# A change to a kernel

A Trainium2 kernel in Tile for eight cores. Each change is traced through the code before it is run; then its result is given, and at the end why.

## The inputs

From the reference program:

~~~python
kernel_name = 'mk_sandwich_d1_jaxref_r4_e679bc'
_drawn_inputs = setup_float32
def setup_float32(seed: int=0):
    np.random.seed(seed)
    _w = jnp.asarray
    def _L0_attn_setup():
        import jax, jax.numpy as jnp
        import numpy as np
        HIDDEN = 512
        N_HEADS = 16
        HEAD_DIM = HIDDEN // N_HEADS
        BATCH = 2
        SEQ = 512
        key = jax.random.key(0)
        ks = jax.random.split(key, 9)
        std = HIDDEN ** (-0.5)
        inp = {'hidden_states': jax.random.normal(ks[0], (BATCH, SEQ, HIDDEN), dtype=jnp.float32), 'q_w': jax.random.normal(ks[1], (HIDDEN, HIDDEN), dtype=jnp.float32) * std, 'k_w': jax.random.normal(ks[2], (HIDDEN, HIDDEN), dtype=jnp.float32) * std, 'v_w': jax.random.normal(ks[3], (HIDDEN, HIDDEN), dtype=jnp.float32) * std, 'o_w': jax.random.normal(ks[4], (HIDDEN, HIDDEN), dtype=jnp.float32) * std, 'q_b': jnp.zeros((HIDDEN,), dtype=jnp.float32), 'k_b': jnp.zeros((HIDDEN,), dtype=jnp.float32), 'v_b': jnp.zeros((HIDDEN,), dtype=jnp.float32), 'o_b': jnp.zeros((HIDDEN,), dtype=jnp.float32)}
        return inp
    _L0_attn_in = _L0_attn_setup()
    def _L0_ffn_setup():
        import jax, jax.numpy as jnp
        import numpy as np
        HIDDEN = 512
        INTER = 2048
        BATCH, LOCAL_SEQ = (2, 1024)
        key = jax.random.key(0)
        k1, k2, k3 = jax.random.split(key, 3)
        h_shard = jax.random.normal(k1, (BATCH, LOCAL_SEQ, HIDDEN), dtype=jnp.float32)
        w_gate_up = jax.random.normal(k2, (2 * INTER, HIDDEN), dtype=jnp.float32) * 0.02
        w_down = jax.random.normal(k3, (HIDDEN, INTER), dtype=jnp.float32) * 0.02
        return {'h_shard': h_shard, 'w_gate_up': w_gate_up, 'w_down': w_down}
    _L0_ffn_in = _L0_ffn_setup()
    _d = {'L0_attn_hidden_states': _L0_attn_in['hidden_states'], 'L0_attn_q_w': _L0_attn_in['q_w'], 'L0_attn_k_w': _L0_attn_in['k_w'], 'L0_attn_v_w': _L0_attn_in['v_w'], 'L0_attn_o_w': _L0_attn_in['o_w'], 'L0_attn_q_b': _L0_attn_in['q_b'], 'L0_attn_k_b': _L0_attn_in['k_b'], 'L0_attn_v_b': _L0_attn_in['v_b'], 'L0_attn_o_b': _L0_attn_in['o_b'], 'L0_ffn_w_gate_up': _L0_ffn_in['w_gate_up'], 'L0_ffn_w_down': _L0_ffn_in['w_down']}
    _x0 = _d['L0_attn_hidden_states']
    _d['L0_attn_hidden_states'] = jax.random.normal(jax.random.fold_in(jax.random.key(0), 1), (2, 1024, 512), dtype=_x0.dtype)
    del _x0
    return _d
def setup_float32(seed=0):
    import zlib
    import numpy as np
    out = dict(_drawn_inputs(seed))
    spreads = {'L0_attn_q_b': (0.0, 0.1),
     'L0_attn_k_b': (0.0, 0.1),
     'L0_attn_v_b': (0.0, 0.1),
     'L0_attn_o_b': (0.0, 0.1)}
    factors = {}
    for name, (base, spread) in spreads.items():
        noise = np.random.default_rng([zlib.crc32(name.encode()), seed]).standard_normal(out[name].shape)
        drawn = base * np.exp(spread * noise) if base else spread * noise
        out[name] = jnp.asarray(drawn.astype(out[name].dtype))
    for name, factor in factors.items():
        out[name] = (out[name] * factor).astype(out[name].dtype)
    return out
def setup_inputs():
    return {k: jnp.asarray(v).astype(jnp.bfloat16) for k, v in setup_float32(0).items()}
~~~

## The kernel

This version passes the check below.

~~~python
from concourse import mybir, bass
from concourse.libnrt import PhysicalAddress, get_dma_mask_from_physical, logical_to_physical_core_id
ET = mybir.EngineType
ALU = mybir.AluOpType
AF = mybir.ActivationFunctionType
BF = mybir.dt.bfloat16
F32 = mybir.dt.float32
EPS = 1e-5
SCALE = 1.0 / (32.0 ** 0.5)
GROUPS = [list(range(8))]
def input_shard_spec():
    r8 = ("core_a", "core_b", "hbm")
    j4 = ("core_b", "hbm")
    return {
        "L0_attn_hidden_states": ("core_a", None, None),
        "L0_attn_q_w": (j4, None),
        "L0_attn_k_w": (j4, None),
        "L0_attn_v_w": (j4, None),
        "L0_attn_q_b": (j4,),
        "L0_attn_k_b": (j4,),
        "L0_attn_v_b": (j4,),
        "L0_attn_o_w": (r8, None),
        "L0_ffn_w_gate_up": (r8, None),
        "L0_ffn_w_down": (None, r8),
    }
def peer_of(arm, rank):
    base = arm.logical - arm.logical % 8
    ph = logical_to_physical_core_id(base + rank, node_id_4=arm.node_id_4, trn_type="TRN2")
    return ph, PhysicalAddress.from_phys(ph)
def kernel(tc, ins, outs):
    nc = tc.nc
    x_in = ins["L0_attn_hidden_states"]
    out = outs[0]
    with (
        tc.sbuf_pool(name="const", bufs=1) as cp,
        tc.sbuf_pool(name="work", bufs=2) as wp,
        tc.sbuf_pool(name="pp", bufs=16) as ppool,
        tc.psum_pool(name="big", bufs=4) as big,
        tc.psum_pool(name="acc", bufs=1) as accp,
        tc.manual_schedule(),
    ):
        xt = cp.tile([128, 8, 512], BF, name="xt")
        xown = cp.tile([128, 2, 512], BF, name="xown")
        wq_raw = cp.tile([128, 3, 512], BF, name="wq_raw")
        o_raw = cp.tile([64, 512], BF, name="o_raw")
        gu_raw = cp.tile([128, 4, 512], BF, name="gu_raw")
        d_raw = cp.tile([128, 4, 256], BF, name="d_raw")
        qb = cp.tile([128, 1], BF, name="qb")
        kb = cp.tile([128, 1], BF, name="kb")
        qb32 = cp.tile([128, 1], F32, name="qb32")
        kb32 = cp.tile([128, 1], F32, name="kb32")
        vb = cp.tile([128, 128], BF, name="vb")
        ob = cp.tile([1, 512], BF, name="ob")
        ident = cp.tile([128, 128], BF, name="ident")
        trim = cp.tile([128, 128], BF, name="trim")
        ones = cp.tile([128, 128], BF, name="ones")
        onesj = cp.tile([128, 4, 32], BF, name="onesj")
        sel = cp.tile([128, 4, 4, 32], BF, name="sel")
        mhalf = cp.tile([128, 4], F32, name="mhalf")
        wqkvT = cp.tile([128, 3, 4, 128], BF, name="wqkvT")
        wa_snd = cp.tile([128, 256 + 1024], BF, name="wa_snd")
        wa = cp.tile([128, 8, 256 + 1024], BF, name="wa")
        wb_snd = cp.tile([128, 1024], BF, name="wb_snd")
        wbf = cp.tile([128, 8, 1024], BF, name="wbf")
        d_snd = cp.tile([128, 1024], BF, name="d_snd")
        wdf = cp.tile([128, 8, 1024], BF, name="wdf")
        o_snd = wa_snd[:, :256].rearrange("p (h c) -> p h c", h=4)
        wo = wa[:, :, :256].rearrange("p r (h c) -> p r h c", h=4)
        wgu = [w.rearrange("p r (q h c) -> p q r h c", q=2, h=4) for w in (wa[:, :, 256:], wbf[:])]
        wd = wdf[:].rearrange("p r (b h) -> p r b h", b=2)
        xnT = [cp.tile([128, 4, 4, 128], BF, name=f"xnT{t}") for t in range(2)]
        qT = [cp.tile([128, 512], BF, name=f"qT{t}") for t in range(2)]
        kT = [cp.tile([128, 512], BF, name=f"kT{t}") for t in range(2)]
        vv = [cp.tile([128, 4, 128], BF, name=f"vv{t}") for t in range(2)]
        at_snd = [cp.tile([128, 4, 128], BF, name=f"at_snd{t}") for t in range(2)]
        at_rcv = [cp.tile([128, 4, 128], BF, name=f"at_rcv{t}") for t in range(2)]
        fin = [[cp.tile([128, 256], BF, name=f"fin{t}{c}") for c in range(2)] for t in range(2)]
        fall = [[cp.tile([128, 8, 256], BF, name=f"fall{t}{c}") for c in range(2)] for t in range(2)]
        xv = x_in[0].rearrange("(n p) f -> p n f", p=128)
        guv = ins["L0_ffn_w_gate_up"].rearrange("(a p) h -> p a h", p=128)
        for n in range(4):
            nc.sync.dma_start(out=xt[:, n], in_=xv[:, n])
        for n in (0, 1):
            nc.sync.dma_start(out=wq_raw[:, n, :], in_=ins[f"L0_attn_{'qkv'[n]}_w"][:, :])
        nc.sync.dma_start(out=gu_raw[:, 0:2], in_=guv[:, 0:2])
        nc.sync.dma_start(out=o_raw[:], in_=ins["L0_attn_o_w"][:, :])
        nc.sync.dma_start(out=qb[:], in_=ins["L0_attn_q_b"].rearrange("(p o) -> p o", o=1))
        nc.sync.dma_start(out=kb[:], in_=ins["L0_attn_k_b"].rearrange("(p o) -> p o", o=1))
        nc.sync.dma_start(out=wq_raw[:, 2, :], in_=ins["L0_attn_v_w"][:, :])
        for n in (4, 6):
            nc.sync.dma_start(out=xt[:, n : n + 2], in_=xv[:, n : n + 2])
        nc.sync.dma_start(out=vb[:], in_=ins["L0_attn_v_b"].rearrange("(o f) -> o f", o=1).to_broadcast([128, 128]))
        nc.sync.dma_start(out=gu_raw[:, 2:4], in_=guv[:, 2:4])
        nc.sync.dma_start(out=d_raw[:], in_=ins["L0_ffn_w_down"].rearrange("(a p) i -> p a i", p=128))
        nc.sync.dma_start(out=ob[:], in_=ins["L0_attn_o_b"].rearrange("(o f) -> o f", o=1))
        pid = nc.sync.partition_id()
        xo = x_in[0].rearrange("(t k p) f -> k p t f", t=2, k=4, p=128)
        nc.sync.dma_start(out=xown[:], in_=xo[bass.ds(pid % 4, 1)].rearrange("k p t f -> p (k t) f"))
        nc.vector.memset(ones[:], 1.0)
        nc.vector.memset(mhalf[:], -0.5)
        nc.scalar.preload_act_table_set("exp_and_others")
        nc.gpsimd.memset(ident[:], 0.0)
        nc.gpsimd.affine_select(out=ident[:], in_=ident[:], compare_op=ALU.not_equal, fill=1.0, base=0, pattern=[[-1, 128]], channel_multiplier=1)
        nc.gpsimd.memset(trim[:], 1.0)
        nc.gpsimd.affine_select(out=trim[:], in_=trim[:], compare_op=ALU.is_ge, fill=0.0, base=0, pattern=[[1, 128]], channel_multiplier=-1)
        nc.gpsimd.memset(sel[:], 0.0)
        nc.gpsimd.affine_select(out=sel[:], in_=sel[:], compare_op=ALU.not_equal, fill=1.0, base=0, pattern=[[-1, 4], [-32, 4], [0, 32]], channel_multiplier=1)
        nc.gpsimd.memset(onesj[:], 0.0)
        for j in range(4):
            nc.gpsimd.memset(onesj[:].rearrange("p j (a b) -> p j a b", b=4)[:, j, :, j], 1.0)
        def warm_up(tile, n):
            for _ in range(n):
                nc.tensor.matmul(tile, ones[:], ones[:].unsqueeze(1).to_broadcast([128, 4, 128]), start=True, stop=True)
        def stats(src, tag):
            st = wp.tile([128, 6], F32, name=f"st_{tag}")
            mv = wp.tile([128, 2], F32, name=f"mv_{tag}")
            rs = wp.tile([128, 1], F32, name=f"rs_{tag}")
            ve = wp.tile([128, 1], F32, name=f"ve_{tag}")
            nc.vector.bn_stats(st[:], src)
            nc.vector.bn_aggr(mv[:], st[:])
            nc.vector.tensor_scalar(ve[:], mv[:, 1:2], EPS, None, ALU.add)
            nc.gpsimd.tensor_tensor(rs[:], ve[:], mhalf[:, 0:1], ALU.pow)
            return mv, rs
        def transposes(srcs, width, tag="big"):
            pt = (big if tag == "big" else accp).tile([128, 8, 128], BF, name="pt", tag=tag)
            for i, s in enumerate(srcs):
                nc.tensor.transpose(pt[:, i, :width], s, ident[: s.shape[0], : s.shape[0]])
            return pt[:, : len(srcs), :width]
        def exchange_attention(cc, t, sem):
            for arm in tc.SwitchCoreId([ET.Pool], n=128):
                r = arm.logical % 8
                tr = []
                for k in range(4):
                    _, pa = peer_of(arm, r // 4 * 4 + k)
                    tr.append(bass.RemoteDMATransfer(
                        dma_engine_mask=0xF << (4 * k), srcs=[at_snd[t][:, k]],
                        dsts=[bass.Dst(at_rcv[t][:, r % 4], rid=pa.rid, pnc=pa.pnc, write_sem=sem.sem)]))
                cc.remote_dma_fused(tr)
            cc.wait_inc(sem, 16, acquire=[at_rcv[t][:]])
        def to_rank0(cc, t, sems):
            for arm in tc.SwitchCoreId([ET.Pool], n=128):
                r = arm.logical % 8
                ph, pa = peer_of(arm, 0)
                mask = get_dma_mask_from_physical(int(arm) % 128, ph)
                for c in range(2):
                    cc.remote_dma_fused([bass.RemoteDMATransfer(
                        dma_engine_mask=mask, srcs=[fin[t][c][:]],
                        dsts=[bass.Dst(fall[t][c][:, r], rid=pa.rid, pnc=pa.pnc, write_sem=sems[c % len(sems)].sem)])])
                if r == 0:
                    n = sum(get_dma_mask_from_physical(peer_of(arm, q)[0], ph).bit_count() for q in range(8))
                    if len(sems) == 1:
                        cc.wait_inc(sems[0], 2 * n, acquire=[fall[t][0][:], fall[t][1][:]])
                    else:
                        for c in range(2):
                            cc.wait_inc(sems[c], n, acquire=[fall[t][c][:]])
        st0 = cp.tile([128, 8, 6], F32, name="st0")
        mv0 = cp.tile([128, 8, 2], F32, name="mv0")
        ve0 = cp.tile([128, 8], F32, name="ve0")
        rs0 = cp.tile([128, 8], F32, name="rs0")
        junk = cp.tile([128, 512], BF, name="junk")
        sums = cp.tile([128, 2, 2], F32, name="sums")
        msq = cp.tile([128, 2], F32, name="msq")
        xns = cp.tile([128, 8, 512], BF, name="xns")
        with tc.collective(replica_groups=GROUPS, shared_outs=[t[:] for t in (wa, wbf, wdf, *at_rcv, *fall[0], *fall[1])], sems=8) as cc:
            s_wa, s_at0, s_wb, s_wd, s_at1, *s_out = cc.sems
            wt = big.tile([128, 512], F32, name="wt", tag="big")
            warm_up(wt[:], 11)
            def ln0_sums(t):
                n = 4 * t + 3
                nc.scalar.activation(junk[:], xt[:, n, :], AF.Identity, accum_out=sums[:, 0, t : t + 1])
                nc.scalar.activation(junk[:], xt[:, n, :], AF.Square, accum_out=sums[:, 1, t : t + 1])
            def ln0_stats(n):
                nc.vector.bn_stats(st0[:, n, :], xt[:, n, :])
                nc.vector.bn_aggr(mv0[:, n, :], st0[:, n, :])
            def ln0_eps(a, b):
                nc.vector.tensor_scalar(ve0[:, a:b], mv0[:, a:b, 1], EPS, None, ALU.add)
            def ln0_small(t):
                n = 4 * t + 3
                nc.vector.tensor_scalar(mv0[:, n, 0:1], sums[:, 0, t : t + 1], 1.0 / 512, None, ALU.mult)
                nc.vector.tensor_tensor(msq[:, t : t + 1], mv0[:, n, 0:1], mv0[:, n, 0:1], ALU.mult)
                nc.vector.tensor_scalar(ve0[:, n : n + 1], sums[:, 1, t : t + 1], 1.0 / 512, EPS, ALU.mult, ALU.add)
                nc.vector.tensor_tensor(ve0[:, n : n + 1], ve0[:, n : n + 1], msq[:, t : t + 1], ALU.subtract)
            def ln0_pow(a, b):
                nc.gpsimd.tensor_tensor(rs0[:, a:b], ve0[:, a:b], mhalf[:, : b - a], ALU.pow)
            def ln0_apply(n):
                nc.vector.tensor_scalar(xns[:, n, :], xt[:, n, :], mv0[:, n, 0:1], rs0[:, n : n + 1], ALU.subtract, ALU.mult)
            def ln0_turn(n, tag, copy):
                pt = transposes([xns[:, n + j, 128 * i : 128 * i + 128] for j in range(2) for i in range(4)], 128, tag)
                copy(xnT[n // 4][:, n % 4 : n % 4 + 2].rearrange("p j h f -> p (j h) f"), pt)
            def attn_weight(i, tag, copy):
                copy(wqkvT[:, i], transposes([wq_raw[:, i, 128 * h : 128 * h + 128] for h in range(4)], 128, tag))
            def gate_up_weight(g, tag, copy):
                pt = transposes([gu_raw[:, 2 * g + q, 128 * h : 128 * h + 128] for q in range(2) for h in range(4)], 128, tag)
                copy((wb_snd[:] if g else wa_snd[:, 256:]).rearrange("p (q c) -> p q c", c=128), pt)
            def down_weight(tag):
                pt = transposes([d_raw[:, a, 128 * b : 128 * b + 128] for b in range(2) for a in range(4)], 128, tag)
                nc.vector.tensor_copy(d_snd[:].rearrange("p (a f) -> p a f", f=128), pt)
            def proj(i, t, tag, engine):
                pq = accp.tile([128, 512], F32, name=f"pq{i}", tag=tag)
                for h in range(4):
                    nc.tensor.matmul(pq[:], wqkvT[:, i, h, :], xnT[t][:, :, h, :], start=h == 0, stop=h == 3)
                dst, bias = ((qT, qb32), (kT, kb32))[i]
                if engine is nc.scalar:
                    nc.scalar.activation(dst[t][:], pq[:], AF.Identity, bias=bias[:])
                else:
                    nc.vector.tensor_scalar(dst[t][:], pq[:], bias[:], None, ALU.add)
            pvs = {}
            def val(t, js):
                if 0 in js:
                    pvs[t] = accp.tile([128, 4, 128], F32, name="pv", tag="po1")
                for j in js:
                    for h in range(4):
                        nc.tensor.matmul(pvs[t][:, j, :], xnT[t][:, j, h, :], wqkvT[:, 2, h, :], start=h == 0, stop=h == 3)
            def val_out(t):
                nc.vector.tensor_tensor(vv[t][:], pvs[t][:], vb[:].unsqueeze(1).to_broadcast([128, 4, 128]), ALU.add)
            steps = [(0, kts) for kts in ([0], [1], [2, 3])] + [(1, kts) for kts in ([0], [1], [2], [3], [4], [5], [6, 7])]
            accs = {}
            probs = {}
            def spans(step):
                t, kts = steps[step]
                at = 0
                for kt in kts:
                    j0 = max(0, kt - 4 * t)
                    w = 512 - 128 * j0
                    yield kt, j0, at, w
                    at += w
            def score(step, h):
                t, kts = steps[step]
                sc = big.tile([128, 512], F32, name="sc", tag="big")
                for kt, j0, at, w in spans(step):
                    nc.tensor.matmul(sc[:, at : at + w], kT[kt // 4][32 * h : 32 * h + 32, 128 * (kt % 4) : 128 * (kt % 4) + 128],
                                     qT[t][32 * h : 32 * h + 32, 128 * j0 :], start=True, stop=True)
                pt = ppool.tile([128, 512], BF, name="P")
                nc.scalar.activation(pt[:, : at + w], sc[:, : at + w], AF.Exp, scale=SCALE)
                probs[step, h] = pt
            def masks(step):
                t, kts = steps[step]
                for h in range(4):
                    for kt, j0, at, w in spans(step):
                        if kt >= 4 * t:
                            p = probs[step, h][:, at : at + 128]
                            if t:
                                nc.vector.tensor_tensor(p, p, trim[:], ALU.mult)
                            else:
                                nc.gpsimd.affine_select(out=p, in_=p, compare_op=ALU.is_ge, fill=0.0, base=0, pattern=[[1, 128]], channel_multiplier=-1)
            def values(step):
                t, kts = steps[step]
                if kts[0] == 0:
                    accs[t] = (accp.tile([128, 512], F32, name="po", tag=f"po{t}"), accp.tile([128, 128], F32, name="ps", tag=f"ps{t}"))
                po, ps = accs[t]
                for kt, j0, at, w in spans(step):
                    for h in range(4):
                        nc.tensor.matmul(po[32 * h : 32 * h + 32, 128 * j0 :], vv[kt // 4][:, kt % 4, 32 * h : 32 * h + 32], probs[step, h][:, at : at + w],
                                         start=kt == 0, stop=kt == 4 * t + 3)
            def row_sums(step):
                t, kts = steps[step]
                po, ps = accs[t]
                for kt, j0, at, w in spans(step):
                    for j in range(j0, 4):
                        for h in range(4):
                            nc.tensor.matmul(ps[32 * h : 32 * h + 32, :], onesj[:, j, :], probs[step, h][:, at + 128 * (j - j0) : at + 128 * (j - j0) + 128],
                                             start=kt == 0 and j == 0, stop=kt == 4 * t + 3 and j == 3)
            def attend(step, *between):
                for h in range(4):
                    score(step, h)
                    if h < len(between):
                        between[h]()
                masks(step)
            def skip():
                pass
            def pv(step):
                return lambda: values(step)
            def sums_of(step):
                return lambda: row_sums(step)
            def normalize(t):
                po, ps = accs[t]
                rec = wp.tile([128, 128], BF, name="rec")
                pc = wp.tile([128, 512], F32, name="pc")
                nc.scalar.copy(pc[:], po[:])
                with nc.allow_low_precision("probabilities are bf16"):
                    nc.vector.reciprocal(rec[:], ps[:])
                rb = big.tile([128, 4, 128], F32, name="rb", tag="big")
                for j in range(4):
                    nc.tensor.matmul(rb[:, j, :], sel[:, j].rearrange("p h d -> p (h d)"), rec[:], start=True, stop=True)
                nc.vector.tensor_tensor(at_snd[t][:].rearrange("p j f -> p (j f)"), pc[:], rb[:].rearrange("p j f -> p (j f)"), ALU.mult)
            mvx = cp.tile([128, 2, 2], F32, name="mvx")
            vxe = cp.tile([128, 2], F32, name="vxe")
            def own_stats():
                for t in range(2):
                    st = wp.tile([128, 6], F32, name="st_x")
                    nc.vector.bn_stats(st[:], xown[:, t, :])
                    nc.vector.bn_aggr(mvx[:, t, :], st[:])
                nc.vector.tensor_scalar(vxe[:], mvx[:, :, 1], EPS, None, ALU.add)
            def post_steps(t):
                po = accp.tile([128, 512], F32, name="pop", tag=f"po{t}")
                nc.tensor.matmul(po[:], ones[0:1, :], ob[:], start=True, stop=False)
                yield
                for k in range(4):
                    nc.tensor.matmul(po[:], at_rcv[t][:, k, :], wo[:, :, k, :], start=False, stop=k == 3)
                mv1, rs1 = stats(po[:], "b")
                cj = wp.tile([128, 512], F32, name="cj")
                cov = wp.tile([128, 1], F32, name="cov")
                nc.vector.scalar_tensor_tensor(cj[:], po[:], mv1[:, 0:1], xown[:, t, :], ALU.subtract, ALU.mult, accum_out=cov[:])
                nc.vector.tensor_scalar(cov[:], cov[:], 2.0 / 512, None, ALU.mult)
                yield
                ve = wp.tile([128, 1], F32, name="ve_c")
                rs2 = wp.tile([128, 1], F32, name="rs_c")
                nc.vector.scalar_tensor_tensor(ve[:], mv1[:, 1:2], rs1[:], cov[:], ALU.mult, ALU.add)
                nc.vector.scalar_tensor_tensor(ve[:], ve[:], rs1[:], vxe[:, t : t + 1], ALU.mult, ALU.add)
                nc.gpsimd.tensor_tensor(rs2[:], ve[:], mhalf[:, 0:1], ALU.pow)
                xr = wp.tile([128, 512], F32, name="xr")
                nc.vector.scalar_tensor_tensor(xr[:], po[:], rs1[:], xown[:, t, :], ALU.mult, ALU.add)
                c1 = wp.tile([128, 1], F32, name="c1")
                m2 = wp.tile([128, 1], F32, name="m2")
                nc.vector.tensor_tensor(c1[:], mv1[:, 0:1], rs1[:], ALU.mult)
                nc.vector.tensor_tensor(m2[:], c1[:], mvx[:, t, 0:1], ALU.add)
                yield
                xn = wp.tile([128, 512], BF, name="xn2")
                nc.vector.tensor_scalar(xn[:], xr[:], m2[:], rs2[:], ALU.subtract, ALU.mult)
                yield
                xn2T = wp.tile([128, 4, 128], BF, name="xn2T")
                pt = transposes([xn[:, 128 * i : 128 * i + 128] for i in range(4)], 128, f"ps{t}")
                nc.vector.tensor_copy(xn2T[:], pt)
                x1 = wp.tile([128, 512], F32, name="x1")
                nc.gpsimd.tensor_scalar(x1[:], xr[:], c1[:], None, ALU.subtract)
                yield x1, xn2T
            acts = {}
            def gate_up(t, xn2T, p):
                if p == 0:
                    acts[t] = wp.tile([128, 4, 4, 128], BF, name="act")
                gu = []
                for u in range(2):
                    pg = big.tile([128, 4, 128], F32, name="pg", tag="big")
                    for rr in range(4):
                        for h in range(4):
                            nc.tensor.matmul(pg[:, rr, :], wgu[p // 2][:, p % 2, 4 * u + rr, h, :], xn2T[:, h, :], start=h == 0, stop=h == 3)
                    gu.append(pg)
                sg = wp.tile([128, 4, 128], F32, name="sg")
                nc.scalar.activation(sg[:], gu[0][:], AF.Tanh, scale=0.5)
                hg = wp.tile([128, 4, 128], F32, name="hg")
                nc.vector.scalar_tensor_tensor(hg[:], sg[:], 1.0, gu[0][:], ALU.add, ALU.mult)
                nc.vector.scalar_tensor_tensor(acts[t][:, p], hg[:], 0.5, gu[1][:], ALU.mult, ALU.mult)
            def down(t, x1, between=lambda p: None):
                act = acts[t]
                pd = [accp.tile([128, 256], F32, name=f"pd{c}", tag=f"{n}{t}") for c, n in enumerate(("po", "ps"))]
                st = wp.tile([128, 2, 6], F32, name="st_d")
                for i, (ps_, c) in enumerate((((0, 1, 2), 0), ((0, 1, 2), 1), ((3,), 0), ((3,), 1))):
                    for p in ps_:
                        for rr in range(4):
                            it = 4 * rr + p
                            nc.tensor.matmul(pd[c][:], act[:, p, rr, :], wd[:, it // 2, it % 2, 256 * c : 256 * c + 256], start=p + rr == 0, stop=p + rr == 6)
                    if ps_ == (3,):
                        nc.vector.bn_stats(st[:, c, :], pd[c][:])
                    between(i)
                mv = wp.tile([128, 2], F32, name="mv_d")
                rs = wp.tile([128, 1], F32, name="rs_d")
                ve = wp.tile([128, 1], F32, name="ve_d")
                nc.vector.bn_aggr(mv[:], st[:].rearrange("p c s -> p (c s)"))
                nc.vector.tensor_scalar(ve[:], mv[:, 1:2], EPS, None, ALU.add)
                nc.gpsimd.tensor_tensor(rs[:], ve[:], mhalf[:, 0:1], ALU.pow)
                y = wp.tile([128, 2, 256], F32, name="y")
                for c in range(2):
                    nc.vector.tensor_scalar(y[:, c, :], pd[c][:], mv[:, 0:1], None, ALU.subtract)
                for c in range(2):
                    nc.vector.scalar_tensor_tensor(fin[t][c][:], y[:, c, :], rs[:], x1[:, 256 * c : 256 * c + 256], ALU.mult, ALU.add)
            ln0_stats(0)
            ln0_stats(1)
            ln0_eps(0, 2)
            ln0_pow(0, 2)
            ln0_sums(0)
            attn_weight(0, "po0", nc.scalar.copy)
            attn_weight(1, "ps0", nc.scalar.copy)
            gate_up_weight(0, "po1", nc.scalar.copy)
            ln0_stats(2)
            ln0_eps(2, 3)
            ln0_small(0)
            ln0_pow(2, 4)
            ln0_apply(0)
            ln0_apply(1)
            ln0_turn(0, "big", nc.scalar.copy)
            ln0_apply(2)
            ln0_apply(3)
            nc.vector.tensor_copy(o_snd, transposes([o_raw[:, 128 * h : 128 * h + 128] for h in range(4)], 64, "ps1"))
            cc.remote_dma_broadcast_einops(wa[:], wa_snd[:], remote_sem=s_wa, repeat="R p f -> S p R f")
            cc.wait_inc(s_wa, 16, acquire=[wa[:]])
            ln0_turn(2, "big", nc.vector.tensor_copy)
            nc.vector.tensor_copy(qb32[:], qb[:])
            nc.vector.tensor_copy(kb32[:], kb[:])
            attn_weight(2, "ps1", nc.vector.tensor_copy)
            ln0_sums(1)
            proj(0, 0, "po0", nc.scalar)
            proj(1, 0, "ps0", nc.scalar)
            ln0_stats(4)
            ln0_stats(5)
            ln0_stats(6)
            ln0_eps(4, 7)
            ln0_small(1)
            ln0_pow(4, 8)
            val(0, (0, 1, 2))
            for n in range(4, 8):
                ln0_apply(n)
            attend(0)
            val(0, (3,))
            ln0_turn(4, "ps0", nc.vector.tensor_copy)
            attend(1)
            ln0_turn(6, "po0", nc.vector.tensor_copy)
            val_out(0)
            attend(2)
            proj(0, 1, "ps1", nc.vector)
            values(0)
            row_sums(0)
            values(1)
            row_sums(1)
            def finish0():
                values(2)
                row_sums(2)
                normalize(0)
            def weights():
                gate_up_weight(1, "ps0", nc.vector.tensor_copy)
            attend(3, skip, finish0)
            exchange_attention(cc, 0, s_at0)
            proj(1, 1, "ps1", nc.vector)
            weights()
            cc.remote_dma_broadcast_einops(wbf[:], wb_snd[:], remote_sem=s_wb, repeat="R p f -> S p R f")
            cc.wait_inc(s_wb, 16, acquire=[wbf[:]])
            val(1, (0, 1, 2, 3))
            val_out(1)
            own_stats()
            attend(4)
            values(3)
            row_sums(3)
            down_weight("ps0")
            cc.remote_dma_broadcast_einops(wdf[:], d_snd[:], remote_sem=s_wd, repeat="R p f -> S p R f")
            cc.wait_inc(s_wd, 16, acquire=[wdf[:]])
            post = post_steps(0)
            next(post)
            attend(5, skip, pv(4), skip, sums_of(4))
            next(post)
            attend(6, skip, pv(5), skip, sums_of(5))
            next(post)
            next(post)
            attend(7, skip, pv(6), skip, sums_of(6))
            state0 = next(post)
            attend(8, skip, pv(7), skip, sums_of(7))
            gate_up(0, state0[1], 0)
            attend(9, skip, pv(8), skip, sums_of(8))
            gate_up(0, state0[1], 1)
            values(9)
            row_sums(9)
            normalize(1)
            exchange_attention(cc, 1, s_at1)
            gate_up(0, state0[1], 2)
            gate_up(0, state0[1], 3)
            post = post_steps(1)
            made = []
            def during(p):
                made.append(next(post))
                if p == 2:
                    made.append(next(post))
            down(0, state0[0], between=during)
            to_rank0(cc, 0, s_out[:1])
            for p in range(4):
                gate_up(1, made[-1][1], p)
            down(1, made[-1][0])
            to_rank0(cc, 1, s_out[1:])
        ov = out.rearrange("b (t j p) (c f) -> t c b p j f", t=2, j=4, p=128, c=2)
        for t in range(2):
            with tc.If(pid == 0):
                for c in range(2):
                    for b in range(2):
                        nc.sync.dma_start(out=ov[t, c, b], in_=fall[t][c][:, 4 * b : 4 * b + 4])
~~~

## The check

Each version is built for the chip and then run in the instruction-level simulator with its race detector on. The run must end, and the outputs must be finite and agree with the reference within bounds. A version can fail by a data race, a semaphore race, a deadlock, NaN or inf, wrong values, a read of memory that it has not written, or a refusal by the build. The simulator fills memory that was never written with NaN and refuses most reads of bytes that still belong to an earlier tile. Tile gives a tile its slot at its first write; tiles of one tag take their slots in the order in which the code first writes them, while other ready work may be reordered; a deadlock over slots is found when the kernel is built.

## Change 1, to the kernel above

~~~diff
--- before.py
+++ after.py
@@ -263,22 +263,22 @@
             def attend(step, *between):
                 for h in range(4):
                     score(step, h)
-                    if h < len(between):
-                        between[h]()
+                    for call in between[h] if h < len(between) else ():
+                        call()
                 masks(step)
-            def skip():
-                pass
-            def pv(step):
-                return lambda: values(step)
-            def sums_of(step):
-                return lambda: row_sums(step)
-            def normalize(t):
+            def do(f, *args):
+                return lambda: f(*args)
+            recs = {}
+            def invert(t):
                 po, ps = accs[t]
                 rec = wp.tile([128, 128], BF, name="rec")
                 pc = wp.tile([128, 512], F32, name="pc")
                 nc.scalar.copy(pc[:], po[:])
                 with nc.allow_low_precision("probabilities are bf16"):
                     nc.vector.reciprocal(rec[:], ps[:])
+                recs[t] = rec, pc
+            def normalize(t):
+                rec, pc = recs[t]
                 rb = big.tile([128, 4, 128], F32, name="rb", tag="big")
                 for j in range(4):
                     nc.tensor.matmul(rb[:, j, :], sel[:, j].rearrange("p h d -> p (h d)"), rec[:], start=True, stop=True)
@@ -392,61 +392,52 @@
             proj(1, 0, "ps0", nc.scalar)
             ln0_stats(4)
             ln0_stats(5)
+            ln0_eps(4, 6)
+            ln0_pow(4, 6)
             ln0_stats(6)
-            ln0_eps(4, 7)
+            ln0_eps(6, 7)
             ln0_small(1)
-            ln0_pow(4, 8)
+            ln0_pow(6, 8)
             val(0, (0, 1, 2))
             for n in range(4, 8):
                 ln0_apply(n)
-            attend(0)
-            val(0, (3,))
-            ln0_turn(4, "ps0", nc.vector.tensor_copy)
-            attend(1)
+            attend(0, [do(ln0_turn, 4, "ps0", nc.vector.tensor_copy)], [], [do(val, 0, (3,))])
             ln0_turn(6, "po0", nc.vector.tensor_copy)
             val_out(0)
-            attend(2)
-            proj(0, 1, "ps1", nc.vector)
-            values(0)
-            row_sums(0)
-            values(1)
-            row_sums(1)
-            def finish0():
-                values(2)
-                row_sums(2)
-                normalize(0)
-            def weights():
-                gate_up_weight(1, "ps0", nc.vector.tensor_copy)
-            attend(3, skip, finish0)
+            attend(1)
+            attend(2, [], [], [do(proj, 0, 1, "ps1", nc.vector)])
+            own_stats()
+            for step in (0, 1):
+                values(step)
+                row_sums(step)
+            attend(3, [], [do(values, 2), do(row_sums, 2), do(invert, 0)])
+            attend(4, [], [do(normalize, 0)], [], [do(proj, 1, 1, "ps1", nc.vector)])
             exchange_attention(cc, 0, s_at0)
-            proj(1, 1, "ps1", nc.vector)
-            weights()
+            attend(5, [do(gate_up_weight, 1, "ps0", nc.vector.tensor_copy)], [], [do(values, 3), do(row_sums, 3)])
             cc.remote_dma_broadcast_einops(wbf[:], wb_snd[:], remote_sem=s_wb, repeat="R p f -> S p R f")
             cc.wait_inc(s_wb, 16, acquire=[wbf[:]])
-            val(1, (0, 1, 2, 3))
-            val_out(1)
-            own_stats()
-            attend(4)
-            values(3)
-            row_sums(3)
-            down_weight("ps0")
+            post = post_steps(0)
+            next(post)
+            made = []
+            def step_post():
+                made.append(next(post))
+            attend(6, [], [step_post], [do(val, 1, (0, 1, 2, 3)), do(val_out, 1)])
+            attend(7, [do(values, 4), do(row_sums, 4)], [], [do(down_weight, "ps0")], [do(values, 5), do(row_sums, 5)])
             cc.remote_dma_broadcast_einops(wdf[:], d_snd[:], remote_sem=s_wd, repeat="R p f -> S p R f")
             cc.wait_inc(s_wd, 16, acquire=[wdf[:]])
-            post = post_steps(0)
-            next(post)
-            attend(5, skip, pv(4), skip, sums_of(4))
-            next(post)
-            attend(6, skip, pv(5), skip, sums_of(5))
-            next(post)
-            next(post)
-            attend(7, skip, pv(6), skip, sums_of(6))
-            state0 = next(post)
-            attend(8, skip, pv(7), skip, sums_of(7))
+            step_post()
+            step_post()
+            attend(8, [], [do(values, 6), do(row_sums, 6)])
+            step_post()
+            state0 = made[-1]
+            attend(9, [do(values, 7), do(row_sums, 7)])
             gate_up(0, state0[1], 0)
-            attend(9, skip, pv(8), skip, sums_of(8))
-            gate_up(0, state0[1], 1)
+            values(8)
+            row_sums(8)
             values(9)
             row_sums(9)
+            invert(1)
+            gate_up(0, state0[1], 1)
             normalize(1)
             exchange_attention(cc, 1, s_at1)
             gate_up(0, state0[1], 2)
@@ -454,9 +445,10 @@
             post = post_steps(1)
             made = []
             def during(p):
-                made.append(next(post))
-                if p == 2:
+                if p < 3:
                     made.append(next(post))
+            made.append(next(post))
+            made.append(next(post))
             down(0, state0[0], between=during)
             to_rank0(cc, 0, s_out[:1])
             for p in range(4):
~~~

### Trace

1. Hunks in diff order.
 - `attend` takes lists of callables per head; `skip`, `pv`, `sums_of` go and `do` arrives.
 - `normalize` is split into `invert(t)` (wp tiles `rec` and `pc`; reads `po`, `ps`) and `normalize(t)` (tag `big`; writes `at_snd[t]`), joined through `recs`.
 - `ln0_eps`/`ln0_pow` for rows 4 to 7 are split into 4:6, then 6:7 and 6:8.
 - The main sequence is reordered: `val`, `val_out`, `ln0_turn`, `proj`, `values`, `row_sums`, `gate_up_weight`, `down_weight`, `own_stats` and the `post_steps` advances move among the `attend` calls. Tags touched: `po0`, `ps0`, `po1`, `ps1` (bufs=1), `big` (4), `P` (16).
 - `during` advances `post` for p < 3, after two advances made before `down`.

2. The `attend` rewrite: `for call in between[h] if h < len(between) else ()` parses as a loop over a conditional expression. Every new call site passes lists, empty ones included, and `do(f, *args)` binds its arguments per call. `step_post` is passed bare inside a list and is callable. The return values of `masks` and `values` are unused. This closes.

3. `invert`/`normalize`: does `normalize` read `rec` and `pc` before anything writes them? `invert(0)` runs in `attend(3, ...)`, `normalize(0)` in `attend(4, ...)`; `invert(1)` precedes `normalize(1)` with only `gate_up(0, state0[1], 1)` between. Tags `rec` and `pc` have two slots and two users in all. ScalarE reads `po` and VectorE reads `ps`, which lie in different tiles and so in different banks. Closed by `recs[t] = rec, pc`.

4. LayerNorm split: `ln0_pow(4, 6)` reads `ve0[:, 4:6]`, written by `ln0_eps(4, 6)`. `ln0_pow(6, 8)` reads column 6, from `ln0_eps(6, 7)`, and column 7, from `ln0_small(1)`, whose `sums` come from the earlier `ln0_sums(1)`. The exponent operand `mhalf[:, : b - a]` has width 2 both times, and GpSimd's operands are all in SBUF. Every column is written before its read.

5. Tags `ps0` and `po0` up to step 2. `proj(1, 0, "ps0")` ends with its activation; then `ln0_turn(4, "ps0")` runs inside `attend(0)`, and its copy frees the bank. `proj(0, 0, "po0")` is followed by `ln0_turn(6, "po0")`. Next `values(0)` takes `po0`/`ps0` as `accs[0]`, used through `row_sums(2)` and freed by `invert(0)`. `gate_up_weight(1, "ps0")` in `attend(5)` follows that, and so does `pop` on `po0` from the first `next(post)`. No later reader of an old tile remains, so these two tags are clean to this point.

6. Tag `ps1`: the transposes of `o_raw`, `attn_weight(2)`, `proj(0, 1)` in `attend(2)`, `proj(1, 1)` in `attend(4)`, then `accs[1]`'s `ps`. Each is evacuated before the next. The scores of step 3 need `qT[1]`, from `attend(2)`; step 7 is the first with kt=4 and needs `kT[1]`, from `attend(4)`. Both are in time.

7. Tag `po1`: which tiles use it, and in what order? The unchanged lines are `pvs[t] = accp.tile([128, 4, 128], F32, name="pv", tag="po1")` for `val`, and `accp.tile([128, 512], F32, name="po", tag=f"po{t}")` for `values` when `kts[0] == 0`. Each tile is 2 KiB per partition, one bank, and the pool has `bufs=1`.
 - First trip: `gate_up_weight(0, "po1")`, freed by its copy. Then `val(0, (0, 1, 2))` opens `pv`; `val(0, (3,))` in `attend(0)` finishes it, and `val_out(0)` reads it. The slot is free.
 - Middle: `attend(5, [...], [], [do(values, 3), do(row_sums, 3)])`. Index 3 of `steps` is `(1, [0])`, because the first three entries belong to t=0. Hence t=1 and `kts[0] == 0`, so `accs[1]` is made with tags `po1` and `ps1`. Its first matmul has kt=0, j0=0 and `start=True`, and it takes the sole `po1` slot.
 - Next: `attend(6, [], [step_post], [do(val, 1, (0, 1, 2, 3)), do(val_out, 1)])`. `0 in js` holds, so a new `pv` tile with tag `po1` is first written here.

8. Can `accs[1]`'s `po` have been released by then? Its later accessors are `values(4)` and `values(5)` in `attend(7)`, `values(6)` in `attend(8)`, `values(7)` in `attend(9)`, then `values(8)`, `values(9)`, and `nc.scalar.copy(pc[:], po[:])` in `invert(1)`. All are written after `val(1, ...)`. The release needs that copy, while the copy needs the `stop=kt == 4 * t + 3` matmul of kt=7.

9. Could the scheduler let `val(1)` wait while the later `values` run? The kernel runs under `tc.manual_schedule()`, and the `val` matmuls precede those `values` matmuls on TensorE; the Trainium skill's TensorE page says that matmuls start and complete in program order. Reordering would not rescue it either: `values(7)` has kt=4 and reads `vv[kt // 4]` = `vv[1]`, which only `val_out(1)` writes, and `val_out(1)` reads the blocked `pv`. So `pv` waits for `po`, `po` waits for `values(7)`, `values(7)` waits for `vv[1]`, and `vv[1]` waits for `pv`. The cycle is closed by data as well as by order, and no slot is spare because `bufs=1`. The removed sequence placed `val(1, (0, 1, 2, 3))` and `val_out(1)` ahead of `values(3)`, which had kept the two tiles disjoint in time.

10. Remaining places: the `P` tag has 16 slots, four per step, so step s reuses the slots of step s-4. Step 4 needs `values(0)`/`row_sums(0)` done, which precede `attend(3)`. Step 6 needs step 2, read in `attend(3)`. Step 7 needs step 3, read in `attend(5)`. Step 8 needs step 4, read at head 0 of `attend(7)`, and step 9 needs step 5, read at head 3 of it. No second cycle there.

11. Generator counts: `post_steps` has five yields. For t=0: `next(post)`, `step_post` in `attend(6)`, two bare `step_post()` calls, and one after `attend(8)`, which makes five, and `state0 = made[-1]` is the pair. For t=1: two before `down` and three from `during` with p = 0, 1, 2, again five. `own_stats()` writes `vxe` and `mvx` ahead of all of these. Python tracing finishes, so no exception pre-empts the slot problem.

12. Sends: `exchange_attention(cc, 0, s_at0)` follows `normalize(0)`, `wb_snd` is written in `attend(5)` before its broadcast, and `d_snd` in `attend(7)` before its own. The order of semaphores and triggers is unchanged: at0, wb, wd, at1.

13. Weighing: one fault was found, the single `po1` slot held by the second accumulator while `val(1)` asks for it. It is certain on every schedule, since `vv[1]` itself stands in the cycle, and a slot cycle is met at build time, before any value or race could be observed. The forecast is a deadlock.

Verdict before the run: it deadlocks (chance of passing: 3 in 100).

### Result

The version deadlocked.

~~~text
concourse.bass_interp.DeadlockException: Deadlock detected!
Tile pv_764 (needed by I-765, InstMatmult from kernel.py::213) is waiting for a slot of tag 'po1' of pool 'acc' (bufs=1); all of that tag's slots are held by po_706.
If the tiles on a line above must be live at the same time, raise bufs= for their tag or give some of them another tag.
Core 0, ins I-766, InstMatmult from kernel.py::213 deadlocked waiting for instruction I-765, InstMatmult from kernel.py::213 to start in instruction I-766
Core 0, ins I-767, InstMatmult from kernel.py::213 deadlocked waiting for instruction I-766, InstMatmult from kernel.py::213 to start in instruction I-767
Core 0, ins I-772, InstMatmult from kernel.py::213 deadlocked waiting for instruction I-771, InstMatmult from kernels/tile_own_e
~~~

## Trying a fix

Steps 7 to 9 found it: pv_764, needed by I-765, is `val(1)`'s tile, and po_706 is the `po` that `values(3)` opened in the only `po1` slot. I-766 and I-767 queue behind; the last line is cut. The repair is to finish `val_out(1)` before `values(3)`.

~~~diff
--- before.py
+++ after.py
@@ -412,5 +412,5 @@
                 row_sums(step)
             attend(3, [], [do(values, 2), do(row_sums, 2), do(invert, 0)])
-            attend(4, [], [do(normalize, 0)], [], [do(proj, 1, 1, "ps1", nc.vector)])
+            attend(4, [], [do(normalize, 0)], [do(val, 1, (0, 1, 2, 3)), do(val_out, 1)], [do(proj, 1, 1, "ps1", nc.vector)])
             exchange_attention(cc, 0, s_at0)
             attend(5, [do(gate_up_weight, 1, "ps0", nc.vector.tensor_copy)], [], [do(values, 3), do(row_sums, 3)])
@@ -422,5 +422,5 @@
             def step_post():
                 made.append(next(post))
-            attend(6, [], [step_post], [do(val, 1, (0, 1, 2, 3)), do(val_out, 1)])
+            attend(6, [], [step_post])
             attend(7, [do(values, 4), do(row_sums, 4)], [], [do(down_weight, "ps0")], [do(values, 5), do(row_sums, 5)])
             cc.remote_dma_broadcast_einops(wdf[:], d_snd[:], remote_sem=s_wd, repeat="R p f -> S p R f")
~~~

`val_out(0)` frees `po1` before `attend(4)`, and `xnT[1]` is complete there, so `pv` opens and is read before `values(3)` takes the slot in `attend(5)`. No buffer or count is added, and the `P` reuse is unchanged. Every slot release on `po0`, `ps0`, `ps1`, `big` and `P` still precedes its next use. The remaining risk is a race among the reordered sends, which the deadlock would have hidden. Chance of passing: 93 in 100.

The patched version passed the check.

The run confirms that the patched version passes the simulator's check; it was not run on a chip. The try's words "reordered sends" are wrong: as step 12 says, the sends keep their order, and only the compute around them moved. The patch cures the fault for the check by ending `pv`'s use of `po1` before the accumulator takes it. It gives up the place of `val(1)` among step 6's scores, though the work still sits between scores, in `attend(4)`. The empty list at head 1 of `attend(5)` also precedes `values(3)`; that place was not run.

## Why change 1 failed

The deciding rule is in the code and the message: `accp` has `bufs=1`, so two tiles of one tag cannot be live together, and here the first could not be released without a result computed through the second.

In the passing kernel, `val(1, (0, 1, 2, 3))` and `val_out(1)` stood before `values(3)`, so `pv` had left `po1` first.

On a chip. The build stops while the instructions are being ordered, so no program exists and nothing reaches a chip.

The trace in hindsight. The forecast was right. Step 7 decided it by listing the users of `po1` in written order, and step 9 closed the cycle through `vv[1]`, and with it the doubt that reordering might save the version. The message confirms the tag, the pool, `bufs=1` and the two tiles. The stop does not settle all that steps 3 to 6, 10 and 12 weigh. The patched version keeps the lines that those steps weigh, apart from the place of `val(1)` and `val_out(1)`, and it passed, so no second fault showed in the simulator.

To carry over. When a change moves work across the first write of a long-lived accumulator, list every tile of that tag in written order with its last reader. With `bufs=1`, a tile of that tag that is first written while the accumulator is live must wait for its last reader. Check that none of the accumulator's remaining work waits for that tile, either through its inputs or through the order of an engine's instructions.
